# A change to a kernel

A Trainium2 kernel in raw Bass. Each change is traced through the code before it is run; then its result is given, and at the end why.

## The inputs

From the reference program:

~~~python
kernel_name = 'mk_prb_d1_jaxref_r2_8f5806'
_drawn_inputs = setup_inputs
def setup_inputs(seed: int=0):
    np.random.seed(seed)
    _w = jnp.asarray
    def _L0_attn_setup():
        import jax, jax.numpy as jnp
        import numpy as np
        D_MODEL = 512
        N_HEADS = 64
        D_HEAD = D_MODEL // N_HEADS
        B = 2
        S = 1024
        def _xavier(key, fan):
            lim = np.sqrt(6.0 / (2 * fan)).astype(np.float32)
            return jax.random.uniform(key, (fan, fan), dtype=jnp.float32, minval=-lim, maxval=lim)
        key = jax.random.key(seed)
        ks = jax.random.split(key, 9)
        blim = 1.0 / np.sqrt(D_MODEL)
        def bias(k):
            return jax.random.uniform(k, (D_MODEL,), dtype=jnp.float32, minval=-blim, maxval=blim)
        return {'x': jax.random.normal(ks[0], (B, S, D_MODEL), dtype=jnp.float32), 'Wq': _xavier(ks[1], D_MODEL), 'bq': bias(ks[2]), 'Wk': _xavier(ks[3], D_MODEL), 'bk': bias(ks[4]), 'Wv': _xavier(ks[5], D_MODEL), 'bv': bias(ks[6]), 'Wo': _xavier(ks[7], D_MODEL), 'bo': jnp.zeros((D_MODEL,), dtype=jnp.float32), 'beta': jnp.zeros((1,), dtype=jnp.float32)}
    _L0_attn_in = _L0_attn_setup()
    def _L0_ffn_setup():
        import jax, jax.numpy as jnp
        import numpy as np
        FP8_MAX = 448.0
        key = jax.random.key(seed)
        k_x, k_w, k_b = jax.random.split(key, 3)
        B, S, IN, OUT = (4, 4096, 512, 512)
        x = jax.random.normal(k_x, (B, S, IN), dtype=jnp.float32)
        w_fp32 = jax.random.normal(k_w, (OUT, IN), dtype=jnp.float32)
        weight_fp8 = w_fp32.astype(jnp.float8_e4m3fn).astype(jnp.float32)
        bias = jax.random.normal(k_b, (OUT,), dtype=jnp.float32)
        input_scale = jnp.ones((1,), dtype=jnp.float32)
        weight_scale = jnp.ones((1,), dtype=jnp.float32)
        return {'x': x, 'weight_fp8': weight_fp8, 'bias': bias, 'input_scale': input_scale, 'weight_scale': weight_scale}
    _L0_ffn_in = _L0_ffn_setup()
    _d = {'L0_attn_x': _L0_attn_in['x'], 'L0_attn_Wq': _L0_attn_in['Wq'], 'L0_attn_bq': _L0_attn_in['bq'], 'L0_attn_Wk': _L0_attn_in['Wk'], 'L0_attn_bk': _L0_attn_in['bk'], 'L0_attn_Wv': _L0_attn_in['Wv'], 'L0_attn_bv': _L0_attn_in['bv'], 'L0_attn_Wo': _L0_attn_in['Wo'], 'L0_attn_bo': _L0_attn_in['bo'], 'L0_attn_beta': _L0_attn_in['beta'], 'L0_ffn_weight_fp8': _L0_ffn_in['weight_fp8'], 'L0_ffn_bias': _L0_ffn_in['bias'], 'L0_ffn_input_scale': _L0_ffn_in['input_scale'], 'L0_ffn_weight_scale': _L0_ffn_in['weight_scale']}
    _x0 = _d['L0_attn_x']
    _d['L0_attn_x'] = jax.random.normal(jax.random.fold_in(jax.random.key(seed), 1), (4, 2048, 512), dtype=_x0.dtype)
    del _x0
    return _d
def setup_inputs(seed=0):
    import zlib
    import numpy as np
    out = dict(_drawn_inputs(seed))
    spreads = {'L0_attn_bo': (0.0, 0.8)}
    factors = {'L0_attn_Wq': 8.0,
     'L0_attn_bq': 24.819,
     'L0_attn_Wk': 8.0,
     'L0_attn_bk': 27.858,
     'L0_attn_Wv': 8.0,
     'L0_attn_bv': 8.0,
     'L0_attn_Wo': 8.0}
    for name, (base, spread) in spreads.items():
        noise = np.random.default_rng([zlib.crc32(name.encode()), seed]).standard_normal(out[name].shape)
        drawn = base * np.exp(spread * noise) if base else spread * noise
        out[name] = jnp.asarray(drawn.astype(out[name].dtype))
    for name, factor in factors.items():
        out[name] = (out[name] * factor).astype(out[name].dtype)
    return out
~~~

## The kernel

This version passes the check below. Parts that the changes do not touch are left out, as marked.

~~~python
from contextlib import ExitStack
import numpy as np
import concourse.bass as bass
import concourse.mybir as mybir
F32 = mybir.dt.float32
F16 = mybir.dt.float16
I32 = mybir.dt.int32
ALU = mybir.AluOpType
ACT = mybir.ActivationFunctionType
AX = mybir.AxisListType
P = 128
SEQS = 4
TOK = P // SEQS
LEN = 2048
DM = 512
HEADS = 64
DH = DM // HEADS
J = 4
GP = 2
SP = 2
G = HEADS // J
CL = G // J
KC = DM // P
STEPS = LEN // TOK
PEELED = 4
LOOP_END = 60
SLOTS = 4
VW = DH + 1
GW = SEQS * VW
EPS = 1e-5
# ... lines 31 to 33 left out
EXPONENT = 0x7F800000
RSQRT_GUESS = 0x5F3759DF
NEWTON = 3
UNROLL = 4
PAIR = 2
MATRICES = 5
MQ, MK, MV, MO, MF = range(MATRICES)
C_ID = 0
C_HEAD = C_ID + P
C_SEQ = C_HEAD + J
C_PAIR = C_SEQ + SEQS
C_TRI = C_PAIR + SP
C_ALL = C_TRI + TOK
class Step:
    def __init__(self, k, off):
        self.k, self.off = k, off
    def __add__(self, n):
        return Step(self.k, self.off + n)
    def __sub__(self, n):
        return self + (-n)
    @property
    def n(self):
        return self.k * UNROLL + self.off
    @property
    def parity(self):
        return self.off % 2
    @property
    def slot(self):
        return self.off % SLOTS
    @property
    def half(self):
        return self.k * (UNROLL // 2) + self.off // 2
    @property
    def quarter(self):
        return self.k * (UNROLL // SLOTS) + self.off // SLOTS
    def exists(self):
        return not isinstance(self.k, int) or 0 <= self.off < STEPS
    def after(self, n):
        return not isinstance(self.k, int) or self.off >= n
def iterations(eng, body, first=0):
    for i in range(first, PEELED):
        body(Step(0, i))
    with eng.Fori(0, (LOOP_END - PEELED) // UNROLL) as k:
        for n in range(UNROLL):
            body(Step(k, PEELED + n))
    for i in range(LOOP_END, STEPS + 2):
        body(Step(0, i))
def build(nc, x, wq, bq, wk, bk, wv, bv, wo, bo, beta, wf, bf, in_scale, w_scale, const, out):
    x_t = x.rearrange("b (t s) d -> t b s d", s=TOK)
    out_t = out.rearrange("b (t s) d -> t b s d", s=TOK)
    with ExitStack() as ctx:
        def sb(name, shape, dt=F32):
            return ctx.enter_context(nc.sbuf_tensor(name, shape, dt))
        def ps(name, cols):
            return ctx.enter_context(nc.psum_tensor(name, [P, cols], F32))
        def sem(name):
            return ctx.enter_context(nc.semaphore(name))
# ... lines 91 to 119 left out
        mv = sb("mv", [P, SLOTS, 2])
        var_e = sb("var_e", [P, PAIR])
        shifted = sb("shifted", [P, PAIR], I32)
        minus_half = sb("minus_half", [P, PAIR])
        three_halves = sb("three_halves", [P, PAIR])
        guess = sb("guess", [P, PAIR])
        newton = sb("newton", [P, NEWTON, 4, PAIR])
        rstd = sb("rstd", [P, SLOTS])
        xn = sb("xn", [P, DM])
        x_split = sb("x_split", [P, 2, DM], F16)
        xT = sb("xT", [P, 2, 2, KC, P], F16)
        xq_rows = sb("xq_rows", [P, DM], F16)
# ... lines 132 to 155 left out
        v_rows = nc.dram_tensor("v_rows", (2, SEQS, TOK, HEADS, VW), F32, kind="Internal").ap()
# ... lines 157 to 199 left out
        newton_steps = sem("newton_steps")
        xn_ready, xh_ready, xl_ready = sem("xn_ready"), sem("xh_ready"), sem("xl_ready")
        x_turned, xq_turned = sem("x_turned"), sem("xq_turned")
        y_ready, yexp_ready, magic_ready = sem("y_ready"), sem("yexp_ready"), sem("magic_ready")
        ysum_ready, yround_ready, xq_ready = sem("ysum_ready"), sem("yround_ready"), sem("xq_ready")
# ... lines 205 to 225 left out
        def bank_number(n):
            return n % 7 if n < qkv_chunks else 3 + (n - qkv_chunks) % 4
        def bank_of(n):
            return setup_banks[bank_number(n)]
        def last_in_bank(n):
            same = [m for m in range(n) if bank_number(m) == bank_number(n)]
            return same[-1] if same else None
        def heads(ap):
            return ap.rearrange("p (h d) -> p h d", d=DH)
        def per_head(ap):
            return ap[:, :, None].to_broadcast([P, HEADS, DH])
        def flat(ap):
            return ap.rearrange("p c s -> p (c s)")
        @block.sync
        def _(sp):
            def load_x(t):
                if t.after(SLOTS):
                    sp.wait_ge(xn_ready, (t - SLOTS + 1).n)
                sp.dma_start(x_in[:, t.slot, :], x_t[t.n]).then_inc(x_loaded[t.slot], 16)
            def write_v(t):
                sp.wait_ge(vp_ready, (t + 1).n)
                if t.after(2):
                    sp.wait_ge(v_moved[t.parity], t.half * 16 * CL)
                sp.dma_start(v_rows[t.parity].rearrange("b s h w -> (b s) h w"), vp[:, t.parity])\
                    .then_inc(v_written[t.parity], 16)
            def read_v(t):
                sp.wait_ge(v_written[t.parity], (t + 2).half * 16)
                if t.after(2):
                    sp.wait_ge(a_done, (t - 1).n)
                for c in range(CL):
                    sp.dma_start(v_groups[TOK * c:TOK * (c + 1), t.parity, c],
                                 v_rows[t.parity, :, :, J * J * c:J * J * (c + 1)].rearrange("b s h w -> s b h w"))\
                        .then_inc(v_moved[t.parity], 16)
            def turn_x(t):
                sp.wait_ge(xl_ready, (t + 1).n)
                if t.after(2):
                    sp.wait_ge(v_done, (t - 1).n)
                sp.dma_start_transpose(xT[:, t.parity].rearrange("p h c s -> p (h c) s"),
                                       x_split[:, :, :].rearrange("p h d -> p (h d)")).then_inc(x_turned, 16)
            def turn_xq(t):
                sp.wait_ge(xq_ready, (t + 1).n)
                if t.after(SLOTS):
                    sp.wait_ge(f_done, (t - SLOTS + 1).n)
                sp.dma_start_transpose(xq[:, t.slot, :, :], xq_rows[:, :]).then_inc(xq_turned, 16)
            def body(i):
                if (i - 1).exists():
                    write_v(i - 1)
                if (i + 1).exists():
                    turn_x(i + 1)
                if (i - 1).exists():
                    read_v(i - 1)
                if i.exists():
                    turn_xq(i)
                if (i + SLOTS).exists():
                    load_x(i + SLOTS)
                t = i - 2
                if t.exists():
                    sp.wait_ge(o_ready, (t + 1).n)
                    sp.dma_start(out_t[t.n], o_sb[:, t.parity, :]).then_inc(stored[t.parity], 16)
                if i.exists():
                    sp.dma_start(x_res[:, i.parity, :], x_t[i.n]).then_inc(r_loaded[i.parity], 16)
            for n, s in enumerate((beta, in_scale, w_scale)):
                sp.dma_start(scal[:, n:n + 1], s.rearrange("(a n) -> a n", a=1).to_broadcast([P, 1]))\
                    .then_inc(m_loaded, 16)
            for t in range(PAIR):
                load_x(Step(0, t))
            sp.dma_start(cst[:, :], const).then_inc(c_loaded, 16)
            for m in turn:
                sp.dma_start(w_nat[m][:, :, :], weights[m].rearrange("(c p) d -> p c d", p=P))\
                    .then_inc(w_loaded[m], 16)
            for t in range(PAIR, SLOTS):
                load_x(Step(0, t))
            turn_x(Step(0, 0))
            sp.wait_ge(v_cleared, 2)
            for i in range(STEPS + 2):
                body(Step(0, i))
            for n in range(2):
                sp.wait_ge(stored[n], 16 * (STEPS // 2))
        @block.gpsimd
        def _(pool):
            gp = nc.gpsimd
            gp.memset(three_halves[:, :], 1.5).then_inc(newton_const, 1)
            pool.wait_ge(newton_const, 1)
            def root(t):
                pool.wait_ge(guess_ready, (t + PAIR).half)
                if t.after(SLOTS):
                    pool.wait_ge(xn_ready, (t - PAIR).n)
                r = guess[:, :]
                for n in range(NEWTON):
                    done = t.half * (4 * NEWTON - 1) + 4 * n
                    sq, half, plus, nxt = (newton[:, n, c, :] for c in range(4))
                    if n == NEWTON - 1:
                        nxt = rstd[:, t.slot:t.slot + PAIR]
                    if n:
                        pool.wait_ge(newton_steps, done)
                    gp.tensor_tensor(sq, r, r, ALU.mult).then_inc(newton_steps, 1)
                    pool.wait_ge(newton_steps, done + 1)
                    gp.tensor_tensor(half, sq, minus_half[:, :], ALU.mult).then_inc(newton_steps, 1)
                    pool.wait_ge(newton_steps, done + 2)
                    gp.tensor_tensor(plus, half, three_halves[:, :], ALU.add).then_inc(newton_steps, 1)
                    pool.wait_ge(newton_steps, done + 3)
                    gp.tensor_tensor(nxt, plus, r, ALU.mult)\
                        .then_inc(newton_steps if n < NEWTON - 1 else rstd_ready, 1)
                    r = nxt
            def low_input(t):
                pool.wait_ge(xh_ready, (t + 1).n)
                if t.after(1):
                    pool.wait_ge(x_turned, t.n * 16)
                gp.tensor_tensor(x_split[:, 1, :], xn[:, :], x_split[:, 0, :], ALU.subtract)\
                    .then_inc(xl_ready, 1)
            def rounding(t):
                pool.wait_ge(y_ready, (t + 1).n)
                pool.wait_ge(magic_ready, (t + 1).n)
                gp.tensor_tensor(y_sum[:, :], y[:, :], y_magic[:, :], ALU.add).then_inc(ysum_ready, 1)
                pool.wait_ge(ysum_ready, (t + 1).n)
                if t.after(1):
                    pool.wait_ge(xq_ready, t.n)
                gp.tensor_tensor(y_round[:, :], y_sum[:, :], y_magic[:, :], ALU.subtract)\
                    .then_inc(yround_ready, 1)
            def pair_values(t):
                pool.wait_ge(vp_ready, (t + 1).n)
                if t.after(1):
                    pool.wait_ge(state_done, t.n)
                for c in range(SP):
                    last = gp.tensor_tensor(v_pairs[:, c].rearrange("p h w -> p (h w)"),
                                            vp[:, t.parity].rearrange("p h w -> p (h w)"),
                                            pair_mask[:, c:c + 1].to_broadcast([P, HEADS * VW]), ALU.mult)
                last.then_inc(vpairs_ready, 1)
            def body(i):
                if (i - 1).exists() and i.exists():
                    pair_values(i - 1)
                if (i + 1).exists():
                    low_input(i + 1)
                if (i + 1).exists():
                    rounding(i + 1)
                if i.parity == 0 and (i + PAIR).exists():
                    root(i + PAIR)
            for n in range(2):
                gp.memset(v_groups[:, n], 0.0).then_inc(v_cleared, 1)
            gp.memset(st_pairs[:, 1].rearrange("p g j c w -> p (g j c w)"), 0.0).then_inc(st_cleared, 1)
            root(Step(0, 0))
            low_input(Step(0, 0))
            rounding(Step(0, 0))
            pool.wait_ge(b_loaded, 16 * 5)
            pool.wait_ge(mult_ready, 1)
            for m in (MK, MQ):
                gp.tensor_tensor(bias[:, m, :], bias[:, m, :],
                                 w_scale_up[:, m:m + 1].to_broadcast([P, DM]), ALU.mult)\
                    .then_inc(bias_ready, 1)
            gp.tensor_tensor(bv_sorted.rearrange("p (u h r) -> p u h r", u=J, h=2),
                             bias[:, MV, :].rearrange("p (h u r) -> p u h r", u=J, h=2),
                             w_scale_up[:, MV:MV + 1, None, None].to_broadcast([P, J, 2, DM // J // 2]), ALU.mult)\
                .then_inc(bias_ready, 1)
            gp.tensor_tensor(bias[:, 3, :], bias[:, 3, :], bias[:, 4, :], ALU.add).then_inc(obias_ready, 1)
            iterations(pool, body)
        @block.scalar
        def _(act):
            sc = nc.scalar
            act.wait_ge(m_loaded, 48)
            sc.activation(exp_beta[:, :], scal[:, 0:1], ACT.Exp).then_inc(beta_exped, 1)
            act.wait_ge(in_inv_ready, 1)
            def high_input(t):
                act.wait_ge(xn_ready, (t + 1).n)
                if t.after(1):
                    act.wait_ge(x_turned, t.n * 16)
                sc.activation(x_split[:, 0, :], xn[:, :], ACT.Copy).then_inc(xh_ready, 1)
                if t.after(1):
                    act.wait_ge(ysum_ready, t.n)
                    act.wait_ge(magic_ready, t.n)
                sc.activation(y[:, :], xn[:, :], ACT.Copy, scale=in_inv[:, :]).then_inc(y_ready, 1)
            def spread_state(t, seqs):
                to = (t + 1).parity
                if seqs[0] == 0:
                    act.wait_ge(strun_ready, (t + 1).n)
                    if t.after(1):
                        act.wait_ge(a_done, t.n)
                    else:
                        act.wait_ge(st_cleared, 1)
                for b in seqs:
                    for u in range(J):
                        last = sc.activation(st_pairs[TOK * b:TOK * (b + 1), to, u::J, :, b % SP, :],
                                             st_run[TOK * u:TOK * (u + 1), b // SP, :, b % SP, :, :],
                                             ACT.Copy)
                if seqs[-1] == SEQS - 1:
                    last.then_inc(stpairs_ready, 1)
            def body(i, last_weights=None, fold=False):
                d = i - 2
                if i.exists() and i.after(1):
                    act.wait_ge(vp_ready, i.n)
                    sc.activation(q_ps[:, :], bias[:, MQ, :], ACT.Copy).then_inc(qseed_ready, 1)
                if (i + 1).exists():
                    high_input(i + 1)
                if i.exists():
                    act.wait_ge(kshift_ready, (i + 1).n)
                    if i.after(2):
                        act.wait_ge(state_done, (i - 1).n)
                        act.wait_ge(kT_ready, (i - 1).n)
                    sc.activation(k_e[:, i.parity, :], k_shift[:, :], ACT.Exp, scale=k_exp_scale[:, :])\
                        .then_inc(ke_ready, 1)
                if d.exists():
                    act.wait_ge(aT_done, (d + 1).n)
                    if d.after(1):
                        act.wait_ge(o_done, d.n)
                    else:
                        act.wait_ge(bvo_done, 1)
                    sc.activation(flat(ah[:, :, :]), aT_ps, ACT.Copy).then_inc(ah_ready, 1)
                if d.exists():
                    if not i.exists():
                        act.wait_ge(o_ready, d.n)
                    if d.off == 0 and isinstance(d.k, int):
                        act.wait_ge(fold_ready, 1)
                    sc.activation(k_ps[:, :], bias[:, 3, :], ACT.Copy, scale=out_up[:, :])\
                        .then_inc(oseed_ready, 1)
                if fold:
                    act.wait_ge(bvT_done, 1)
                    sc.activation(flat(ah[:, :, :]), aT_ps, ACT.Copy).then_inc(bvh_ready, 1)
                if last_weights:
                    last_weights()
                if d.exists() and (i - 1).exists():
                    spread_state(d, range(2, 4))
                if i.exists():
                    act.wait_ge(qshift_ready, (i + 1).n)
                    if i.after(1):
                        act.wait_ge(qT_ready, i.n)
                    sc.activation(q_e[:, :], q_shift[:, :], ACT.Exp, scale=q_exp_scale[:, :])\
                        .then_inc(qe_ready, 1)
                if (i - 1).exists() and i.exists():
                    spread_state(i - 1, range(0, 2))
                if (i + 1).exists():
                    if d.exists():
                        act.wait_ge(o_ready, (d + 1).n)
                    sc.activation(k_ps[:, :], bias[:, MK, :], ACT.Copy).then_inc(kseed_ready, 1)
                if i.exists():
                    act.wait_ge(qT_ready, (i + 1).n)
                    if i.after(2):
                        act.wait_ge(scores_done, (i - 1).n)
                    for j in range(J):
                        last = sc.activation(q_heads[:, i.parity, :, j, :], qT[:, i.parity, :, :],
                                             ACT.Copy, scale=head_mask[:, j:j + 1])
                    last.then_inc(qheads_ready, 1)
            def high_parts(m):
                for c in range(KC):
                    n = turn.index(m) * KC + c
                    act.wait_ge(wt_done, n + 1)
                    sc.activation(w_hi[:, m, c, :], bank_of(n), ACT.Copy,
                                  scale=w_mult[:, m:m + 1]).then_inc(wh_ready, 1)
            def late_weights():
                act.wait_ge(w_loaded[MO], 16)
                for oc in range(KC):
                    last = sc.activation(wo_sorted[:, oc, :].rearrange("p (u h r) -> p u h r", u=J, h=2),
                                         w_nat[MO][:, oc, :].rearrange("p (h u r) -> p u h r", u=J, h=2),
                                         ACT.Copy)
                last.then_inc(wo_ordered, 1)
                act.wait_ge(mult_ready, 2)
                high_parts(MF)
                high_parts(MO)
                act.wait_ge(wl_ready, chunks - KC)
                sc.activation(lo_abs, w_lo[:, MF, :, :].rearrange("p c d -> p (c d)"), ACT.Abs,
                              accum_out=lo_sum[:, :]).then_inc(lo_summed, 1)
            high_input(Step(0, 0))
            act.wait_ge(w_loaded[MV], 16)
            for n, b in enumerate((bq, bk, bv, bo, bf)):
                act.dma_start(bias[:, n, :], b.rearrange("(a n) -> a n", a=1).to_broadcast([P, DM]))\
                    .then_inc(b_loaded, 16)
            act.wait_ge(mult_ready, 1)
            high_parts(MK)
            high_parts(MQ)
            high_parts(MV)
            act.wait_ge(primed, 1)
            act.wait_ge(bias_ready, 2)
            sc.activation(k_ps[:, :], bias[:, MK, :], ACT.Copy).then_inc(kseed_ready, 1)
            sc.activation(q_ps[:, :], bias[:, MQ, :], ACT.Copy).then_inc(qseed_ready, 1)
            body(Step(0, 0), last_weights=late_weights)
            body(Step(0, 1), fold=True)
            iterations(act, body, first=2)
        @block.vector
        def _(dve):
            links = [0]
            def link(instruction):
                instruction.then_inc(chain, 1)
                links[0] += 1
                dve.wait_ge(chain, links[0])
            v = nc.vector
            link(v.memset(st_run[:, :, :, :, :, :], 0.0))
            link(v.memset(st_pairs[:, 0].rearrange("p g j c w -> p (g j c w)"), 0.0))
            def statistics(t):
                dve.wait_ge(x_loaded[t.slot], (t + SLOTS).quarter * 16)
                v.bn_stats(stats[:, :], x_in[:, t.slot, :]).then_inc(stats_ready, 1)
                dve.wait_ge(stats_ready, (t + 1).n)
                dve.sem_inc(dve_waited, 1)
                v.bn_aggr(mv[:, t.slot, :], stats[:, :]).then_inc(mv_ready, 1)
                dve.wait_ge(mv_ready, (t + 1).n)
            def variances(t):
                pair = slice(t.slot, t.slot + PAIR)
                if t.after(PAIR):
                    dve.wait_ge(rstd_ready, t.half)
                v.tensor_scalar(var_e[:, :], mv[:, pair, 1], EPS, None, ALU.add).then_inc(var_ready, 1)
                v.tensor_scalar(minus_half[:, :], mv[:, pair, 1], EPS, -0.5, ALU.add, ALU.mult)
                dve.wait_ge(var_ready, (t + PAIR).half)
                v.tensor_scalar(shifted[:, :], var_e[:, :].bitcast(I32), 1, None,
                                ALU.logical_shift_right).then_inc(half_ready, 1)
                dve.wait_ge(half_ready, (t + PAIR).half)
                v.tensor_scalar(guess[:, :].bitcast(I32), shifted[:, :], -1, RSQRT_GUESS,
                                ALU.mult, ALU.add).then_inc(guess_ready, 1)
            def normalise(t):
                dve.wait_ge(rstd_ready, (t + PAIR).half)
                if t.after(1):
                    dve.wait_ge(xl_ready, t.n)
                    dve.wait_ge(y_ready, t.n)
                v.tensor_scalar(xn[:, :], x_in[:, t.slot, :], mv[:, t.slot, 0:1],
                                rstd[:, t.slot:t.slot + 1], ALU.subtract, ALU.mult).then_inc(xn_ready, 1)
            def magic(t):
                dve.wait_ge(y_ready, (t + 1).n)
                v.tensor_scalar(y_exp[:, :].bitcast(I32), y[:, :].bitcast(I32), EXPONENT, None,
                                ALU.bitwise_and).then_inc(yexp_ready, 1)
                dve.wait_ge(yexp_ready, (t + 1).n)
                if t.after(1):
                    dve.wait_ge(yround_ready, t.n)
                v.tensor_scalar(y_magic[:, :], y_exp[:, :], FP8_MIN_NORMAL, ROUND_TO_4_BITS,
                                ALU.max, ALU.mult).then_inc(magic_ready, 1)
            def quantise(t):
                dve.wait_ge(yround_ready, (t + 1).n)
                if t.after(1):
                    dve.wait_ge(xq_turned, t.n * 16)
                v.tensor_scalar(xq_rows[:, :], y_round[:, :], FP8_MAX, -FP8_MAX, ALU.min, ALU.max)\
                    .then_inc(xq_ready, 1)
            def shift(i, bank, done, mx, mx_ready, sh, sh_ready, exped):
                dve.wait_ge(done, (i + 1).n)
                v.tensor_reduce(mx[:, :], heads(bank[:, :]), AX.X, ALU.max).then_inc(mx_ready, 1)
                dve.wait_ge(mx_ready, (i + 1).n)
                if i.after(1):
                    dve.wait_ge(exped, i.n)
                v.tensor_tensor(heads(sh[:, :]), heads(bank[:, :]), per_head(mx[:, :]), ALU.subtract)\
                    .then_inc(sh_ready, 1)
            def mask_state(t):
                dve.wait_ge(state_done, (t + 1).n)
                for n in range(SEQS // SP):
                    last = v.tensor_tensor(
                        st_masked[:, n].rearrange("p q c j w -> p (q c) j w"),
                        st_ps[:, n, :].rearrange("p (g j w) -> p g j w", j=J, w=VW),
                        head_mask[:, None, :, None].to_broadcast([P, G // 2, J, VW]), ALU.mult)
                last.then_inc(masked_ready, 1)
            def add_state(t):
                dve.wait_ge(masked_ready, (t + 1).n)
                if t.after(1):
                    dve.wait_ge(stpairs_ready, t.n)
                v.tensor_tensor(st_run[:, :, :, :, :, :], st_run[:, :, :, :, :, :], st_masked[:, :, :, :, :, :],
                                ALU.add).then_inc(strun_ready, 1)
            def mask_scores(t, b):
                dve.wait_ge(scores_done, (t + 1).n)
                v.tensor_tensor(att[:, b, :, :, :].rearrange("p u j s -> p (u j) s"),
                                s_banks[:, b, :, :].rearrange("p u (j s) -> p (u j) s", s=TOK),
                                tri[:, None, :].to_broadcast([P, G, TOK]), ALU.mult).then_inc(att_ready, 1)
            def normalise_attention(t):
                dve.wait_ge(a_done, (t + 1).n)
                for n in range(2):
                    a_n_ps = a_view[:, n, :].rearrange("p (m w) -> p m w", w=VW)
                    last = v.reciprocal(den_rec[:, n, :], a_n_ps[:, :, DH])
                last.then_inc(rec_ready, 1)
                dve.wait_ge(rec_ready, (t + 1).n)
                if t.after(1):
                    dve.wait_ge(aT_done, t.n)
                for n in range(SEQS // SP):
                    a_n_ps = a_view[:, n, :].rearrange("p (m c w) -> p m c w", c=SP, w=VW)
                    rec = den_rec[:, n, :].rearrange("p (m c) -> p m c", c=SP)
                    last = v.tensor_tensor(
                        a_n[:, SP * n:SP * (n + 1), :, :].rearrange("p c m d -> p m c d"),
                        a_n_ps[:, :, :, 0:DH],
                        rec[:, :, :, None].to_broadcast([P, G, SP, DH]), ALU.mult)
                last.then_inc(an_ready, 1)
            def key_sums(i):
                dve.wait_ge(ke_ready, (i + 1).n)
                v.tensor_reduce(k_sum[:, :], heads(k_e[:, i.parity, :]), AX.X, ALU.add)\
                    .then_inc(ksum_ready, 1)
                dve.wait_ge(ksum_ready, (i + 1).n)
                if i.after(2):
                    dve.wait_ge(state_done, (i - 1).n)
                    dve.wait_ge(v_written[i.parity], i.half * 16)
                v.reciprocal(vp[:, i.parity, :, DH].rearrange("p (l q j) -> p q l j", l=GP, j=J),
                             k_sum[:, :].rearrange("p (q l j) -> p q l j", l=GP, j=J))\
                    .then_inc(krec_ready, 1)
                if i.after(2):
                    dve.wait_ge(scores_done, (i - 1).n)
                v.transpose(kT[:, i.parity].rearrange("p g s -> p (g s)"), k_e[:, i.parity, :])\
                    .then_inc(kT_ready, 1)
            def output(t):
                dve.wait_ge(o_done, (t + 1).n)
                dve.wait_ge(r_loaded[t.parity], (t + 2).half * 16)
                if t.after(2):
                    dve.wait_ge(stored[t.parity], t.half * 16)
                v.scalar_tensor_tensor(o_sb[:, t.parity, :], k_ps[:, :], out_dn[:, :],
                                       x_res[:, t.parity, :], ALU.mult, ALU.add).then_inc(o_ready, 1)
            def scale_values(i):
                dve.wait_ge(v_done, (i + 1).n)
                dve.wait_ge(krec_ready, (i + 1).n)
                v.tensor_tensor(vp[:, i.parity, :, 0:DH], heads(q_ps[:, :]),
                                vp[:, i.parity, :, DH:VW].to_broadcast([P, HEADS, DH]), ALU.mult)\
                    .then_inc(vp_ready, 1)
            def split_low(t):
                dve.wait_ge(ah_ready, (t + 1).n)
                v.tensor_tensor(flat(al[:, :, :]), aT_ps, flat(ah[:, :, :]), ALU.subtract)\
                    .then_inc(al_ready, 1)
            def turn_queries(i):
                dve.wait_ge(qe_ready, (i + 1).n)
                if i.after(2):
                    dve.wait_ge(qheads_ready, (i - 1).n)
                    dve.wait_ge(a_done, (i - 1).n)
                v.transpose(qT[:, i.parity].rearrange("p g s -> p (g s)"), q_e[:, :]).then_inc(qT_ready, 1)
            def body(i, last_weights=None, fold=False):
                t, d = i - 1, i - 2
                if (i + 1).exists():
                    normalise(i + 1)
                if (i + 3).exists():
                    statistics(i + 3)
                if i.exists():
                    shift(i, k_ps, k_done, k_max, kmax_ready, k_shift, kshift_ready, ke_ready)
                if t.exists():
                    mask_scores(t, 0)
                    mask_scores(t, 1)
                if d.exists():
                    split_low(d)
                if t.exists():
                    mask_scores(t, 2)
                    mask_scores(t, 3)
                if i.parity == 0 and (i + PAIR).exists():
                    variances(i + PAIR)
                if fold:
                    dve.wait_ge(bvh_ready, 1)
                    v.tensor_tensor(flat(al[:, :, :]), aT_ps, flat(ah[:, :, :]), ALU.subtract)\
                        .then_inc(bvl_ready, 1)
                if last_weights:
                    last_weights()
                if i.exists():
                    shift(i, q_ps, q_done, q_max, qmax_ready, q_shift, qshift_ready, qe_ready)
                if t.exists() and i.exists():
                    mask_state(t)
                if i.exists():
                    key_sums(i)
                if fold:
                    dve.wait_ge(bvo_done, 1)
                    dve.wait_ge(obias_ready, 1)
                    v.scalar_tensor_tensor(bias[:, 3, :], q_ps[:, :], out_dn[:, :], bias[:, 3, :],
                                           ALU.mult, ALU.add).then_inc(fold_ready, 1)
                if i.exists():
                    turn_queries(i)
                if (i + 1).exists():
                    magic(i + 1)
                if d.exists():
                    output(d)
                if t.exists() and i.exists():
                    add_state(t)
                if t.exists():
                    normalise_attention(t)
                if (i + 1).exists():
                    quantise(i + 1)
                if i.exists():
                    scale_values(i)
            def largest(m):
                dve.wait_ge(w_loaded[m], 16)
                v.tensor_reduce(amax[:, m:m + 1], w_nat[m][:, :, :], AX.XY, ALU.max,
                                apply_absolute_value=True).then_inc(amax_ready, 1)
            def spread_top(n, done):
                dve.wait_ge(amax_turned, done)
                link(v.tensor_reduce(top[0:n, :], top_ps[0:n, 0:P], AX.X, ALU.max))
                v.tensor_copy(top_row[0:n, :], top[0:n, 0:1].to_broadcast([n, P])).then_inc(top_spread, 1)
            def largest_low():
                dve.wait_ge(lo_turned, 1)
                v.tensor_reduce(lo_total[0:1, :], top_ps[0:1, 0:P], AX.X, ALU.max).then_inc(lo_shared, 1)
            def powers(part):
                link(v.tensor_scalar(amax_all[:, part], amax_all[:, part], 1e-18, 1e18, ALU.max, ALU.min))
                link(v.tensor_scalar(w_top[:, part].bitcast(I32), amax_all[:, part].bitcast(I32), EXPONENT,
                                     None, ALU.bitwise_and))
                link(v.tensor_scalar(w_scale_dn[:, part], w_top[:, part], 2.0, None, ALU.mult))
                link(v.reciprocal(w_scale_up[:, part], w_scale_dn[:, part]))
            def low_parts(m):
                for c in range(KC):
                    n = turn.index(m) * KC + c
                    dve.wait_ge(wh_ready, n + 1)
                    v.scalar_tensor_tensor(w_lo[:, m, c, :], bank_of(n),
                                           w_mult[:, m:m + 1], w_hi[:, m, c, :], ALU.mult, ALU.subtract)\
                        .then_inc(wl_ready, 1)
            def late_weights():
                dve.wait_ge(mult_ready, 2)
                low_parts(MF)
                low_parts(MO)
                largest_low()
            dve.wait_ge(m_loaded, 48)
            link(v.reciprocal(in_rec[:, :], scal[:, 1:2]))
            v.tensor_scalar(in_inv[:, :], in_rec[:, :], 1e30, -1e30, ALU.min, ALU.max)\
                .then_inc(in_inv_ready, 1)
            statistics(Step(0, 0))
            statistics(Step(0, 1))
            variances(Step(0, 0))
            link(v.tensor_tensor(both_scales[:, :], scal[:, 1:2], scal[:, 2:3], ALU.mult))
            link(v.tensor_scalar(neg_scales[:, :], both_scales[:, :], -1.0, None, ALU.mult))
            link(v.tensor_tensor(abs_scales[:, :], both_scales[:, :], neg_scales[:, :], ALU.max))
            largest(MK)
            normalise(Step(0, 0))
            largest(MQ)
            magic(Step(0, 0))
            largest(MV)
            quantise(Step(0, 0))
            spread_top(MO, 1)
            dve.wait_ge(amax_shared, 1)
            link(v.tensor_copy(amax_all[:, 0:MO], top_ps[:, P:P + MO]))
            powers(slice(0, MO))
            v.tensor_copy(w_mult[:, 0:MO], w_scale_up[:, 0:MO]).then_inc(mult_ready, 1)
            dve.wait_ge(mult_ready, 1)
            low_parts(MK)
            low_parts(MQ)
            low_parts(MV)
            largest(MF)
            largest(MO)
            spread_top(MATRICES - MO, 2)
            dve.wait_ge(amax_shared, 2)
            link(v.tensor_copy(amax_all[:, MO:], top_ps[:, P:P + MATRICES - MO]))
            link(v.tensor_tensor(amax_all[:, MF:], amax_all[:, MF:], abs_scales[:, :], ALU.mult))
            powers(slice(MO, MATRICES))
            link(v.tensor_tensor(up_product[:, :], w_scale_up[:, MO:MF], w_scale_up[:, MV:MO], ALU.mult))
            link(v.tensor_tensor(out_up[:, :], up_product[:, :], w_scale_up[:, MF:], ALU.min))
            link(v.tensor_tensor(w_mult[:, MO:MF], out_up[:, :], w_scale_dn[:, MV:MO], ALU.mult))
            v.tensor_tensor(w_mult[:, MF:], both_scales[:, :], out_up[:, :], ALU.mult).then_inc(mult_ready, 1)
            link(v.reciprocal(out_dn[:, :], out_up[:, :]))
            dve.wait_ge(beta_exped, 1)
            link(v.tensor_tensor(q_exp_scale[:, :], exp_beta[:, :], w_scale_dn[:, MQ:MQ + 1], ALU.mult))
            link(v.tensor_tensor(k_exp_scale[:, :], exp_beta[:, :], w_scale_dn[:, MK:MK + 1], ALU.mult))
            dve.wait_ge(c_loaded, 16)
            statistics(Step(0, 2))
            body(Step(0, 0), last_weights=late_weights)
            body(Step(0, 1), fold=True)
            iterations(dve, body, first=2)
        @block.tensor
        def _(pe):
            mm = nc.tensor.matmul
            transpose = nc.tensor.transpose
            def v_head(g):
                return J * (G // GP * (g % GP) + g // GP)
            def class_group(c, u):
                return G // 2 * (c % 2) + GP * u + c // 2
            def project(bank, t, m, seeded):
                for c in range(KC):
                    mm(bank[:, :], xT[:, t.parity, 0, c, :], w_hi[:, m, c, :], start=(c == 0 and not seeded),
                       stop=False, skip_group_check=seeded)
                    mm(bank[:, :], xT[:, t.parity, 0, c, :], w_lo[:, m, c, :], start=False, stop=False,
                       skip_group_check=seeded)
                    last = mm(bank[:, :], xT[:, t.parity, 1, c, :], w_hi[:, m, c, :], start=False,
                              stop=(c == KC - 1), skip_group_check=seeded)
                return last
            def project_out(bank, rest):
                for j in range(J):
                    mm(bank[:, :], ah[:, j, :], w_hi[:, MO, j, :], start=(j == 0 and not rest), stop=False,
                       skip_group_check=rest)
                    mm(bank[:, :], ah[:, j, :], w_lo[:, MO, j, :], start=False, stop=False,
                       skip_group_check=rest)
                    last = mm(bank[:, :], al[:, j, :], w_hi[:, MO, j, :], start=False, stop=(j == J - 1),
                              skip_group_check=rest)
                return last
# ... lines 783 to 814 left out
            def keys(i):
                pe.wait_ge(x_turned, (i + 1).n * 16)
                pe.wait_ge(kseed_ready, (i + 1).n)
                project(k_ps, i, MK, seeded=True).then_inc(k_done, 1)
            def queries(i):
                pe.wait_ge(qseed_ready, (i + 1).n)
                project(q_ps, i, MQ, seeded=True).then_inc(q_done, 1)
            def values(i, fold):
                if fold:
                    pe.wait_ge(fold_ready, 1)
                pe.wait_ge(qshift_ready, (i + 1).n)
                project(q_ps, i, MV, seeded=False).then_inc(v_done, 1)
            def turn_attention(t):
                pe.wait_ge(an_ready, (t + 1).n)
                for b in range(SEQS):
                    last = transpose(aT_ps.rearrange("p (j b s) -> p b j s", b=SEQS, s=TOK)[:, b],
                                     a_n[:, b, :, :].rearrange("p g d -> p (g d)"), ident)
                last.then_inc(aT_done, 1)
            def quantised(t, low_part):
                pe.wait_ge(xq_turned, (t + 1).n * 16)
                pe.wait_ge(oseed_ready, (t + 1).n)
                for c in range(KC):
                    last = mm(k_ps[:, :], xq[:, t.slot, c, :], w_hi[:, MF, c, :], start=False,
                              stop=False, skip_group_check=True)
                    if low_part:
                        last = mm(k_ps[:, :], xq[:, t.slot, c, :], w_lo[:, MF, c, :], start=False,
                                  stop=False, skip_group_check=True)
                last.then_inc(f_done, 1)
            def output_product(t):
                pe.wait_ge(ah_ready, (t + 1).n)
                pe.wait_ge(al_ready, (t + 1).n)
                project_out(k_ps, rest=True).then_inc(o_done, 1)
            def inter(t):
# ... lines 848 to 855 left out
                for h in range(2):
                    for gp in range(GP):
                        for u in range(J):
                            g = G // 2 * h + GP * u + gp
                            for n in range(SEQS // SP):
                                rows = slice(SP * TOK * n, SP * TOK * (n + 1))
                                mm(a_rows[TOK * u:TOK * (u + 1), n, h, gp].rearrange("p j r -> p (j r)"),
                                   qT[rows, t.parity, g, :],
                                   st_pairs[rows, t.parity, g].rearrange("p j c w -> p (j c w)"),
                                   start=(h == 0 and gp == 0), stop=False, skip_group_check=True)
            def intra(t):
                pe.wait_ge(att_ready, (t + 1).n * SEQS)
# ... lines 868 to 878 left out
            def body(i, low_part=True, last_weights=None, fold=False):
                t, d = i - 1, i - 2
                if i.exists():
                    keys(i)
                if t.exists():
                    scores(t)
                if d.exists():
                    turn_attention(d)
                if fold:
                    pe.wait_ge(bias_ready, 3)
                    pe.wait_ge(wl_ready, chunks)
                    for j in range(J):
                        last = transpose(aT_ps[:, P * j:P * (j + 1)], bv_sorted[:, P * j:P * (j + 1)], ident)
                    last.then_inc(bvT_done, 1)
                if i.exists():
                    queries(i)
                if last_weights:
                    last_weights()
                if t.exists() and i.exists():
                    state(t)
                if t.exists():
                    inter(t)
                if fold:
                    pe.wait_ge(vp_ready, 1)
                    pe.wait_ge(bvh_ready, 1)
                    pe.wait_ge(qshift_ready, (i + 1).n)
                    project_out(q_ps, rest=False).then_inc(bvo_done, 1)
                if d.exists():
                    quantised(d, low_part)
                    output_product(d)
                if t.exists():
                    intra(t)
                if i.exists():
                    values(i, fold)
# ... lines 913 to 930 left out
            def turn_top(part, ready, done):
                n = part.stop - part.start
                pe.wait_ge(amax_ready, ready)
                transpose(top_ps[0:n, 0:P], amax[:, part], ident).then_inc(amax_turned, 1)
                pe.wait_ge(top_spread, done)
                transpose(top_ps[:, P:P + n], top_row[0:n, :], ident[0:n, 0:n]).then_inc(amax_shared, 1)
            def late_weights():
                turn_top(slice(MO, MATRICES), MATRICES, 2)
                transpose_weights(MF)
                transpose_weights(MO)
                pe.wait_ge(lo_summed, 1)
                transpose(top_ps[0:1, 0:P], lo_sum[:, :], ident).then_inc(lo_turned, 1)
# ... lines 943 to 957 left out
_INS = ["L0_attn_x", "L0_attn_Wq", "L0_attn_bq", "L0_attn_Wk", "L0_attn_bk", "L0_attn_Wv", "L0_attn_bv",
        "L0_attn_Wo", "L0_attn_bo", "L0_attn_beta", "L0_ffn_weight_fp8", "L0_ffn_bias",
        "L0_ffn_input_scale", "L0_ffn_weight_scale"]
def constants():
    c = np.zeros((P, C_ALL), np.float32)
    p = np.arange(P)
    c[:, C_ID:C_ID + P] = np.eye(P)
    c[:, C_HEAD:C_HEAD + J] = (p[:, None] % TOK) // DH == np.arange(J)
    c[:, C_SEQ:C_SEQ + SEQS] = p[:, None] // TOK == np.arange(SEQS)
    c[:, C_PAIR:C_PAIR + SP] = (p[:, None] // TOK) % SP == np.arange(SP)
    c[:, C_TRI:C_TRI + TOK] = p[:, None] % TOK <= np.arange(TOK)
    return c
def kernel(**inputs):
    import concourse.bacc as bacc
    from concourse.bass_utils import run_bass_kernel_spmd
    nc = bacc.Bacc("TRN2", target_bir_lowering=False, num_devices=1)
    arrays = {name: np.ascontiguousarray(inputs[name]) for name in _INS}
    arrays["const"] = constants()
    args = [nc.dram_tensor(name, a.shape, F32, kind="ExternalInput").ap() for name, a in arrays.items()]
    out = nc.dram_tensor("out", (SEQS, LEN, DM), F32, kind="ExternalOutput").ap()
    build(nc, *args, out)
    r = run_bass_kernel_spmd(nc, [arrays], core_ids=[0])
    return r.results[0]["out"]
~~~

## The check

Each version is built for the chip and then run in the instruction-level simulator with its race detector on. The run must end, and the outputs must be finite and agree with the reference within bounds. A version can fail by a data race, a semaphore race, a deadlock, NaN or inf, wrong values, a read of memory that it has not written, or a refusal by the build. The simulator fills memory that was never written with NaN and refuses most reads of bytes that still belong to an earlier tile. The race detector takes semaphore waits and drains, with what follows from them, as order. Queue order serves between TensorE's matmuls and transposes, except in the row-tile case below; on another engine it does not order a compute instruction's write after an earlier compute instruction's read, whatever the distance. It also counts as data races, when nothing orders them, two engines on one PSUM bank and 32-partition quadrant, reads included; two matmuls from different row tiles of one tiling mode into one bank and quadrant; and two Pool instructions in which different Q7 cores both read or both write the same 16 partitions, the cores being counted from each operand's start partition. A wait on an engine's compute instruction covers its earlier compute instructions. Most reads of SBUF or PSUM bytes last written under another tensor's name are refused, padding included.

## Change 1, to the kernel above

~~~diff
--- before.py
+++ after.py
@@ -352,10 +352,10 @@
                                             pair_mask[:, c:c + 1].to_broadcast([P, HEADS * VW]), ALU.mult)
                 last.then_inc(vpairs_ready, 1)
             def body(i):
+                if (i + 1).exists():
+                    low_input(i + 1)
                 if (i - 1).exists() and i.exists():
                     pair_values(i - 1)
-                if (i + 1).exists():
-                    low_input(i + 1)
                 if (i + 1).exists():
                     rounding(i + 1)
                 if i.parity == 0 and (i + PAIR).exists():
@@ -387,12 +387,12 @@
             def high_input(t):
                 act.wait_ge(xn_ready, (t + 1).n)
                 if t.after(1):
-                    act.wait_ge(x_turned, t.n * 16)
-                sc.activation(x_split[:, 0, :], xn[:, :], ACT.Copy).then_inc(xh_ready, 1)
-                if t.after(1):
                     act.wait_ge(ysum_ready, t.n)
                     act.wait_ge(magic_ready, t.n)
                 sc.activation(y[:, :], xn[:, :], ACT.Copy, scale=in_inv[:, :]).then_inc(y_ready, 1)
+                if t.after(1):
+                    act.wait_ge(x_turned, t.n * 16)
+                sc.activation(x_split[:, 0, :], xn[:, :], ACT.Copy).then_inc(xh_ready, 1)
             def spread_state(t, seqs):
                 to = (t + 1).parity
                 if seqs[0] == 0:
@@ -410,11 +410,11 @@
                     last.then_inc(stpairs_ready, 1)
             def body(i, last_weights=None, fold=False):
                 d = i - 2
+                if (i + 1).exists():
+                    high_input(i + 1)
                 if i.exists() and i.after(1):
                     act.wait_ge(vp_ready, i.n)
                     sc.activation(q_ps[:, :], bias[:, MQ, :], ACT.Copy).then_inc(qseed_ready, 1)
-                if (i + 1).exists():
-                    high_input(i + 1)
                 if i.exists():
                     act.wait_ge(kshift_ready, (i + 1).n)
                     if i.after(2):
@@ -442,7 +442,7 @@
                 if last_weights:
                     last_weights()
                 if d.exists() and (i - 1).exists():
-                    spread_state(d, range(2, 4))
+                    spread_state(d, range(3, 4))
                 if i.exists():
                     act.wait_ge(qshift_ready, (i + 1).n)
                     if i.after(1):
@@ -450,7 +450,7 @@
                     sc.activation(q_e[:, :], q_shift[:, :], ACT.Exp, scale=q_exp_scale[:, :])\
                         .then_inc(qe_ready, 1)
                 if (i - 1).exists() and i.exists():
-                    spread_state(i - 1, range(0, 2))
+                    spread_state(i - 1, range(0, 3))
                 if (i + 1).exists():
                     if d.exists():
                         act.wait_ge(o_ready, (d + 1).n)
@@ -635,20 +635,18 @@
                 t, d = i - 1, i - 2
                 if (i + 1).exists():
                     normalise(i + 1)
-                if (i + 3).exists():
-                    statistics(i + 3)
+                if (i + 1).exists():
+                    magic(i + 1)
                 if i.exists():
                     shift(i, k_ps, k_done, k_max, kmax_ready, k_shift, kshift_ready, ke_ready)
                 if t.exists():
                     mask_scores(t, 0)
                     mask_scores(t, 1)
-                if d.exists():
-                    split_low(d)
                 if t.exists():
                     mask_scores(t, 2)
                     mask_scores(t, 3)
-                if i.parity == 0 and (i + PAIR).exists():
-                    variances(i + PAIR)
+                if d.exists():
+                    split_low(d)
                 if fold:
                     dve.wait_ge(bvh_ready, 1)
                     v.tensor_tensor(flat(al[:, :, :]), aT_ps, flat(ah[:, :, :]), ALU.subtract)\
@@ -659,6 +657,10 @@
                     shift(i, q_ps, q_done, q_max, qmax_ready, q_shift, qshift_ready, qe_ready)
                 if t.exists() and i.exists():
                     mask_state(t)
+                if t.exists() and i.exists():
+                    add_state(t)
+                if i.exists():
+                    turn_queries(i)
                 if i.exists():
                     key_sums(i)
                 if fold:
@@ -666,14 +668,12 @@
                     dve.wait_ge(obias_ready, 1)
                     v.scalar_tensor_tensor(bias[:, 3, :], q_ps[:, :], out_dn[:, :], bias[:, 3, :],
                                            ALU.mult, ALU.add).then_inc(fold_ready, 1)
-                if i.exists():
-                    turn_queries(i)
-                if (i + 1).exists():
-                    magic(i + 1)
                 if d.exists():
                     output(d)
-                if t.exists() and i.exists():
-                    add_state(t)
+                if i.parity == 0 and (i + PAIR).exists():
+                    variances(i + PAIR)
+                if (i + 3).exists():
+                    statistics(i + 3)
                 if t.exists():
                     normalise_attention(t)
                 if (i + 1).exists():
~~~

### Trace

1. The hunks in order.
   - Pool `body`: `low_input(i + 1)` goes before `pair_values(i - 1)`.
   - ACT `high_input`: `y` is written before `x_split[:, 0]`, and the waits move with their writes.
   - ACT `body`: `high_input(i + 1)` goes before the `q_ps` seed.
   - `spread_state`: the split of `range(4)` becomes 0..2 and 3.
   - DVE `body`: `magic` is earlier; `split_low` follows all four `mask_scores`; `add_state` and `turn_queries` precede `key_sums`.
   - DVE `body`: `variances(i + PAIR)` and then `statistics(i + 3)` follow `output(d)` (buffers `mv`, `stats`, `var_e`, `minus_half`, `guess`).

2. Pool: can the new order wait in a cycle? `low_input(i+1)` waits `xh_ready >= i+2`, which ACT gives in `high_input(i+1)`. That needs `xn_ready >= i+2` from `normalise(i+1)`, first in DVE body i, `ysum_ready >= i+1` and `magic_ready >= i+1`, from `rounding(i)` and `magic(i)` one body earlier, plus `x_turned >= (i+1)*16`, the transposes through `turn_x(i)`. It does not need `vpairs_ready` of step i-1. No cycle.

3. ACT `high_input(t)`: `y` is overwritten after `ysum_ready >= t.n` and `magic_ready >= t.n`, so both readers of the old `y` are done. `x_split[:, 0]` is written after `x_turned >= t.n*16`, so the transpose has read it. `normalise` waits `y_ready >= t.n` and `xl_ready >= t.n`; the latter follows `xh_ready`, so both ACT reads of `xn` are covered.

4. The `q_ps` seed after `high_input(i+1)`: does DVE need the seed to reach that point? DVE body i starts with `normalise(i+1)` and `magic(i+1)`, and neither needs `q_done(i)`. The seed still waits `vp_ready >= i.n`, after `scale_values(i-1)`. It closes.

5. `magic(i+1)` early: it waits `y_ready >= i+2`, now ACT's first work in body i, and `yround_ready >= i+1`, from `rounding(i)` in Pool body i-1. At i=0, `high_input(1)` needs `ysum_ready >= 1` and `magic_ready >= 1`, both from the prologue. It closes.

6. `spread_state`: body i-1 writes sequences 0, 1, 2 of state i-2; body i writes sequence 3 and increments `stpairs_ready`. `seqs[0] == 0` and `seqs[-1] == SEQS - 1` still hold once each. `add_state(t)` waits `stpairs_ready >= t.n`, which ACT body i reaches before its `qshift_ready` wait, without needing `add_state(t)`. It closes. `inter` and `state` are partly left out and are not guessed at.

7. `split_low` needs `ah_ready`, independent of `mask_scores`. `turn_queries(i)` waits `qe_ready` of step i, and `qheads_ready` and `a_done` of earlier steps, none produced by `key_sums(i)`. The fold at i=1 waits `bvo_done` as before. No fault appears in the printed lines.

8. `variances(i+2)` before `statistics(i+3)`: which statistics are there? The call reads `mv[:, pair, 1]` with `pair = slice(t.slot, t.slot + PAIR)`, so two tiles, i+2 and i+3. For i=0, t=2, the slice is slots 2 and 3. The prologue runs `statistics(Step(0, 0))`, `(0, 1)` and `(0, 2)`, so slots 0, 1, 2 are written. Slot 3 is written only by `v.bn_aggr(mv[:, t.slot, :], ...)` in `statistics(3)`, in body 0 after the new `variances(2)` call. No memset touches `mv`. So `var_e` and `minus_half` take their second column from never-written bytes.

9. Is it ordered or hung instead? `bn_aggr` for tile 3 comes after a wait on `stats_ready >= 4`, met by a later DVE instruction than `variances`, so that wait covers the earlier read: no data race. `variances(2)` waits `rstd_ready >= t.half`, which is 1 for t=2 and is met by `root(0)`. The waits of body 0 before it close too, so it is reached.

10. What follows: the unwritten bytes are NaN in the simulator, so `mv + EPS` gives NaN in `var_e` and `minus_half`. The shift and the guess read and write int32, but `half = sq * minus_half` on Pool is NaN, then `rstd` slot 3, then `xn` of tile 3. At i=2, `variances(4)` reads slots 0 and 1; slot 0 holds tile 4 but slot 1 still holds tile 1. That is finite and wrong, and the same repeats up to i=60, where slot 3 still holds tile 59 in place of tile 63.

11. Ranking: the read of `mv` slot 3 in body 0 is certain on every schedule and met before the stale variances of later pairs. The memory is never written, and the fill turns the read into NaN at the first arithmetic instruction. The forecast is NaN on the way, with the unwritten read as its cause and G as the close alternative label.

Verdict before the run: it produces NaN or inf (chance of passing: 2 in 100).

### Result

The version read memory that it had not written, or went out of bounds.

~~~text
RuntimeError: Attempt to read data for sbuf tensor mv (id: 38) accessed memory that's partially uninitialized
~~~

## Trying a fix

Step 8 found this fault. The message's `mv` "partially uninitialized" fits `mv[:, pair, 1]` in `variances(2)`: of slots 2 and 3, slot 3 is unwritten; id 38 only labels the tensor. Putting `statistics(i + 3)` first cures this and step 10's stale pairs, keeping both late.

~~~diff
--- before.py
+++ after.py
@@ -671,8 +671,8 @@
                 if d.exists():
                     output(d)
+                if (i + 3).exists():
+                    statistics(i + 3)
                 if i.parity == 0 and (i + PAIR).exists():
                     variances(i + PAIR)
-                if (i + 3).exists():
-                    statistics(i + 3)
                 if t.exists():
                     normalise_attention(t)
~~~

`statistics(i + 3)` ends with `mv_ready >= i + 4`, so both slots are current before `variances(i + 2)`, up to tiles 62 and 63. Its load needs only earlier steps, and Pool's `root` can follow before the next `normalise`. The remaining risk is a fault hidden so far: `turn_queries` now precedes the `kT` transpose, and the waits in `scores` are left out. A pass is likely. Chance of passing: 84 in 100.

The patched version passed the check.

The run confirms that `statistics(i + 3)` ahead of `variances(i + PAIR)` cures the fault; the patched version was not run on a chip. It gives up only the swapped order of these two calls, and both stay after `output(d)`. The old place of `statistics`, after `normalise(i + 1)`, would also put it first, but takes back more of the change. The pass shows no fault from the new place of `turn_queries`, though no run tested that hunk alone.

## Why change 1 failed

The rule comes from the check: a version can fail by a read of memory that it has not written, whatever the arithmetic then makes of it. Before the change, `statistics(i + 3)` stood directly after `normalise(i + 1)`, ahead of `variances` in the same body, so both slots of the pair were current.

A chip would be harmed by the code's own arithmetic: tile 3 would use leftover bytes, and every later odd tile the variance of the tile four before it, as tile 5 uses tile 1 (not run).

The trace in hindsight. The forecast outcome was wrong, its cause right: step 8 decides the case. Step 11 is false at "the fill turns the read into NaN at the first arithmetic instruction" and at "The forecast is NaN on the way": the run stopped at the read itself, so no NaN reached a result. Step 10's chain through `half = sq * minus_half` to `xn` was not reached: the run stopped at the read. Its later recount, slot 1 still holding tile 1 at i=2 and slot 3 holding tile 59 at i=60, agrees with the code but was not run. The patched version removes that second fault too. The result settles step 9's question whether the read is reached. Step 6 left `inter` and `state` open: part of `inter` and all of the definition of `state` are left out.

To carry over. When a change reorders a per-tile producer and a consumer that reads a pair of slots, list for the first trip which slots the prologue has written, and for a later trip which tile each slot holds.
